# Adaptive-norm mLSTM layer followed by a gated mixture-of-experts feed-forward

A Trainium2 kernel in raw Bass, and a series of changes to it. Each change is traced through the code, then its result is given.

Five engine programs run in parallel and are ordered only by counted semaphores; each `body(b, ...)` does the expert products of row `b` while it finishes the mLSTM and routing of row `b + 1` and starts row `b + 2`. The printed slices imply `B` = 8, `T` = 512, `E` = 8 and `NU` = 2, so a row has `N` = 16 expert steps. In each step TensorE makes an up product in PSUM, VectorE clamps it and multiplies it by a gate into `hg` (counted by `s_hg`), the result is split into high and low parts, and TensorE accumulates the down product. ScalarE copies the next row's gates into `gate_rows`, and the sync engine broadcasts them by DMA into `gate_bc[b % 2]`, one copy per expert (except expert 0 of rows 0 and `B - 1`), counted per chunk of experts on `s_gbc[k]`. The prologue lets VectorE build the modulation columns `mods`: `s_mods` marks the shifts and scales, and `s_dve0` counts three stages that end with the two gate columns.

## The inputs

The reference program's inputs, by name, type and shape:

~~~text
L0_attn_x: float32 [8, 512, 128]
L0_attn_norm_w: float32 [128]
L0_attn_Wq: float32 [64, 128]
L0_attn_Wk: float32 [64, 128]
L0_attn_Wv: float32 [64, 128]
L0_attn_wi_w: float32 [1, 128]
L0_attn_wi_b: float32 [1]
L0_attn_wf_w: float32 [1, 128]
L0_attn_wf_b: float32 [1]
L0_attn_Wo: float32 [64, 128]
L0_attn_bo: float32 [64]
L0_attn_Wout: float32 [128, 64]
L0_ffn_Wr: float32 [128, 8]
L0_ffn_br: float32 [8]
L0_ffn_W1: float32 [8, 128, 256]
L0_ffn_b1: float32 [8, 256]
L0_ffn_W2: float32 [8, 256, 128]
L0_ffn_b2: float32 [8, 128]
L0_c: float32 [8, 128]
L0_wmod: float32 [128, 768]
~~~

## The kernel

This version passes the check below. Parts that the changes do not touch are left out, as marked.

~~~python
import concourse.bass as bass
from concourse import mybir
from contextlib import ExitStack
def adaln_mlstm_moe_kernel(
    nc: bass.Bass,
    x_in: bass.AP,
    norm_w: bass.AP,
    Wq: bass.AP,
    Wk: bass.AP,
    Wv: bass.AP,
    wi_w: bass.AP,
    wi_b: bass.AP,
    wf_w: bass.AP,
    wf_b: bass.AP,
    Wo: bass.AP,
    bo: bass.AP,
    Wout: bass.AP,
    Wr: bass.AP,
    br: bass.AP,
    W1: bass.AP,
    b1: bass.AP,
    W2: bass.AP,
# ... lines 23 to 26 left out
):
# ... lines 28 to 30 left out
    ALU = mybir.AluOpType
    ACT = mybir.ActivationFunctionType
    P = 128
    B, T, D = x_in.shape
    DH = Wq.shape[0]
    E = Wr.shape[1]
    FF = W1.shape[2]
    NT = T // P
    NU = FF // P
    N = E * NU
    LAG = 3
    NMOD = wmod.shape[1] // D
    LN_EPS, RMS_EPS = 1e-5, 1e-6
    SCALE = float(DH) ** -0.5
    FAR = 1e30
    NZ = DH + 2
    NVO = NZ + DH
    NS = DH + 1
    LO, LO2 = 32, 64
    GK = P
    R_C, R_B1, R_WI, R_WF, R_NORM, R_END = 0, B, B + E * NU, B + E * NU + 1, B + E * NU + 2, B + E * NU + 3
    WIDTH = [T - P * j for j in range(NT)]
    START = [sum(WIDTH[:j]) for j in range(NT)]
    NW = sum(WIDTH)
    CONSTS = 8 + E
    POOL_STEPS = (1, 8, 9, 10, 11, 12, 13, 14, 15)
    BEFORE_LAST_STEPS = (1, 8, 12, 13, 15)
    LAST_STEPS = (1, 4, 6, 8, 10, 12)
    WIDE_FILL = {8: 1, 9: 1, 10: 1, 11: 1, 12: 1, 13: 2}
    CHUNKS = ((0, 1), (1, 2), (2, 4), (4, E))
    ctx = ExitStack()
    with ctx:
        def sb(name, shape, dt=fp32):
            return ctx.enter_context(nc.sbuf_tensor(name, shape, dt))
        def sem(name):
            return ctx.enter_context(nc.semaphore(name))
        ident = sb("ident", [P, P])
        ones = sb("ones", [P, P])
        warm = sb("warm", [P, P])
        tri = sb("tri", [P, P])
        far = sb("far", [P, P])
        mean_col = sb("mean_col", [P, 1])
        neg_row = sb("neg_row", [1, T])
        iota_e = sb("iota_e", [P, E])
        minus_half = sb("minus_half", [P, NT])
        mask_e = sb("mask_e", [P, N, E])
        small_rows = sb("small_rows", [R_END, D])
        qk_raw = sb("qk_raw", [2 * DH, D])
        vo_raw = sb("vo_raw", [2 * DH, D])
        wout_raw = sb("wout_raw", [D, DH])
        wmod_sb = sb("wmod_sb", [D, NMOD * D])
        w1_raw = sb("w1_raw", [D, E, FF])
        w2_raw = sb("w2_raw", [P, E, NU, D])
        b2_raw = sb("b2_raw", [GK, D])
        wr_sb = sb("wr_sb", [D, E])
# ... lines 86 to 100 left out
        w1_lo = sb("w1_lo", [D, E, FF], fp32r)
        w2_hi = sb("w2_hi", [P, E, NU, D], fp32r)
        w2_lo = sb("w2_lo", [P, E, NU, D], fp32r)
        neg_b1 = sb("neg_b1", [P, N])
        b1_sel = sb("b1_sel", [P, N, LO2 + E])
        b2_parts3 = sb("b2_parts3", [GK, D], fp32r)
        x_all = sb("x_all", [P, B * T])
        h2_hi = sb("h2_hi", [D, 2 * T], fp32r)
        h2_lo = sb("h2_lo", [D, 2 * T], fp32r)
        gate_rows = sb("gate_rows", [LO2 + E, T])
        gateT = sb("gateT", [GK, 2 * T], fp32r)
        gate_bc = [sb(f"gate_bc{k}", [P, E, T]) for k in range(2)]
        stats = [sb(f"stats{k}", [P, NT, 6]) for k in range(2)]
        mv = [sb(f"mv{k}", [P, NT, 2]) for k in range(2)]
        var_eps = [sb(f"var_eps{k}", [P, NT]) for k in range(2)]
        rstd = [sb(f"rstd{k}", [P, NT]) for k in range(2)]
        xn = [sb(f"xn{k}", [P, NT, D]) for k in range(2)]
        hT = sb("hT", [D, T])
        h_ga = sb("h_ga", [D, T])
        sq = sb("sq", [D, T])
        ms_eps = sb("ms_eps", [P, NT])
        rms = sb("rms", [P, NT])
        rms2 = sb("rms2", [P, NT])
        rms_inv = sb("rms_inv", [P, NT])
        kk = sb("kk", [2 * DH, T], fp32r)
# ... lines 126 to 156 left out
        bank = [ctx.enter_context(nc.psum_tensor(f"bank{k}", [P, 512], fp32)) for k in range(8)]
        up_bank, b2_bank = bank[0:4], bank[4]
        bA, bB, bC = bank[5], bank[6], bank[7]
        s_small = sem("s_small")
        s_wqko = sem("s_wqko")
# ... lines 162 to 173 left out
        s_wT = sem("s_wT")
        s_cols = sem("s_cols")
        s_tanhc = sem("s_tanhc")
        s_silu = sem("s_silu")
        s_mod = sem("s_mod")
        s_proj = sem("s_proj")
        s_dve0 = sem("s_dve0")
        s_mods = sem("s_mods")
        s_diag = sem("s_diag")
        s_gab = sem("s_gab")
        s_wga = sem("s_wga")
        s_zero = sem("s_zero")
        s_warm = sem("s_warm")
        s_gz = sem("s_gz")
        s_mask0 = sem("s_mask0")
        s_b1 = sem("s_b1")
        s_b2w = sem("s_b2w")
        s_b2s = sem("s_b2s")
        s_b2z = sem("s_b2z")
        s_b2h = sem("s_b2h")
        s_b2l = sem("s_b2l")
        s_whi = sem("s_whi")
        s_wlo = sem("s_wlo")
        s_st = [sem(f"s_st{k}") for k in range(2)]
        s_mv = [sem(f"s_mv{k}") for k in range(2)]
# ... lines 199 to 244 left out
        s_ix = sem("s_ix")
        s_td = sem("s_td")
        s_te = sem("s_te")
        s_ts = sem("s_ts")
        s_g1 = sem("s_g1")
        s_g2 = sem("s_g2")
        s_gab2 = sem("s_gab2")
        s_gates = sem("s_gates")
        s_gT = sem("s_gT")
        s_grow = sem("s_grow")
        s_gfirstT = sem("s_gfirstT")
        s_gfirst = sem("s_gfirst")
        s_gbc = [sem(f"s_gbc{k}") for k in range(len(CHUNKS))]
        s_ghi = sem("s_ghi")
        s_glo = sem("s_glo")
        s_up = sem("s_up")
        s_hg = sem("s_hg")
        s_hghi = sem("s_hghi")
        s_lo_dve = sem("s_lo_dve")
        s_lo_pool = sem("s_lo_pool")
        s_dn = sem("s_dn")
        s_ysb = sem("s_ysb")
        s_yT = sem("s_yT")
        s_o = sem("s_o")
        s_out = sem("s_out")
        def vzo(j, start, stop):
            o = j % 2 * NVO
            return (bA, bB)[j // 2][:, o + start:o + stop]
        def gate_bank(start):
            return bank[3] if start else bB
        def y_banks(b):
            return ((bB, 0, T // 2), (bA, T // 2, T)) if b == B - 1 else ((bank[4], 0, T),)
        FIRST_GATE_BANK = {0: bank[4], B - 1: bA}
        block = ctx.enter_context(nc.Block())
        x_v = x_in.rearrange("b (j p) d -> b p j d", p=P)
        out_v = out.rearrange("b (j p) d -> b p j d", p=P)
        def row(ap, b):
            return ap[:, bass.ds(b * T, T)]
        def row2(ap, b):
            return ap[:, b % 2 * T:(b % 2 + 1) * T]
        def bcast(ap, n):
            return ap.unsqueeze(2).to_broadcast([ap.shape[0], ap.shape[1], n])
        def wait_apart(eng, of, value):
            eng.wait_ge(of, value)
        def pool_steps(b):
            return LAST_STEPS if b == B - 1 else BEFORE_LAST_STEPS if b == B - 2 else POOL_STEPS
        def los(b, n, by_pool):
            whole = sum(1 for r in range(b) for m in range(N) if (m in pool_steps(r)) == by_pool)
            return whole + sum(1 for m in range(n + 1) if (m in pool_steps(b)) == by_pool)
        def last_turns(body):
            body(B - 3, True, True, False, lambda n: True)
            body(B - 2, True, False, False, lambda n: True)
            body(B - 1, False, False, False, lambda n: n < N)
        @block.sync
        def _(sp):
            def load_x(b, n, of):
                sp.dma_start(x_all[:, b * T:(b + n) * T].rearrange("p (j d) -> p j d", j=n * NT),
                             x_v[b:b + n].rearrange("b p j d -> p b j d").rearrange("p b j d -> p (b j) d")).then_inc(of, 16)
            sp.dma_start(small_rows[R_C:R_C + B, :], c_in).then_inc(s_small, 16)
            sp.dma_start(small_rows[R_B1:R_WI, :], b1.rearrange("e (u f) -> (e u) f", f=P)).then_inc(s_small, 16)
            sp.dma_start(small_rows[R_WI:R_WF, :], wi_w).then_inc(s_small, 16)
            load_x(0, 1, s_x0)
            sp.dma_start(wout_raw[:, :], Wout).then_inc(s_wqko, 16)
            sp.dma_start(wmod_sb[:, :], wmod).then_inc(s_wmod, 16)
            load_x(1, 1, s_x_row1)
            sp.dma_start(wr_sb[:, :], Wr).then_inc(s_bc, 16)
            sp.dma_start(zb_bc[:, 0:1], wi_b.partition_broadcast(P)).then_inc(s_bc, 16)
            sp.dma_start(zb_bc[:, 1:2], wf_b.partition_broadcast(P)).then_inc(s_bc, 16)
            sp.dma_start(bo_bc[:, :], bo.partition_broadcast(P)).then_inc(s_bc, 16)
            sp.dma_start(br_bc[:, :], br.partition_broadcast(P)).then_inc(s_bc, 16)
            sp.dma_start(w1_raw[:, :, :], W1.rearrange("e h f -> h e f")).then_inc(s_w1, 16)
            sp.dma_start(w2_raw[:, :, :, :].rearrange("f e u h -> f (e u) h"),
                         W2.rearrange("e (u f) h -> f (e u) h", f=P)).then_inc(s_w2, 16)
            sp.dma_start(b2_raw[0:E, :], b2).then_inc(s_b2, 16)
            sp.dma_start(b2_raw[LO:LO + E, :], b2).then_inc(s_b2, 16)
            sp.dma_start(b2_raw[LO2:LO2 + E, :], b2).then_inc(s_b2, 16)
            load_x(2, B - 2, s_x_rest)
            def gates_out(b):
                if b >= 2:
                    sp.wait_ge(s_hg, (b - 1) * N)
                sp.wait_ge(s_grow, b + 1)
                for k, (lo, hi) in enumerate(CHUNKS):
                    if k == 0 and b in FIRST_GATE_BANK:
                        continue
                    for e in range(lo, hi):
                        sp.dma_start(gate_bc[b % 2][:, e, :], gate_rows[e:e + 1, :].unsqueeze(1).to_broadcast([1, P, T])).then_inc(s_gbc[k], 16)
            gates_out(0)
            for b in range(B):
                if b + 1 < B:
                    gates_out(b + 1)
                halves = y_banks(b)
                for k, (bank_, c0, c1) in enumerate(halves):
                    sp.wait_ge(s_o, b + 1 + k)
                    sp.dma_start(out_v[b, :, c0 // P:c1 // P, :],
                                 row(x_all, b)[:, c0:c1].rearrange("p (j d) -> p j d", d=D)).then_inc(s_out, 16)
            sp.wait_ge(s_out, 16 * (B + 1))
        @block.gpsimd
        def _(pool):
# ... lines 343 to 363 left out
            def norm(k, b, first=False):
                wait_apart(pool, s_mv[k], b + 1)
                g.tensor_scalar(var_eps[k][:, :], mv[k][:, :, 1], LN_EPS, None, ALU.add).then_inc(s_ve[k], 1)
                if k == 0 and not first:
                    wait_apart(pool, s_xT, b)
                g.tensor_tensor(xn[k][:, :, :], row(x_all, b).rearrange("p (j d) -> p j d", j=NT),
                                bcast(mv[k][:, :, 0], D), ALU.subtract).then_inc(s_xc[k], 1)
                pool.wait_ge(s_ve[k], b + 1)
                g.tensor_tensor(rstd[k][:, :], var_eps[k][:, :], minus_half[:, :], ALU.pow).then_inc(s_rs[k], 1)
                pool.wait_ge(s_xc[k], b + 1)
                wait_apart(pool, s_rs[k], b + 1)
                g.tensor_tensor(xn[k][:, :, :], xn[k][:, :, :], bcast(rstd[k][:, :], D), ALU.mult).then_inc(s_xn[k], 1)
            def body(b, end, start, ahead, live, opening=False):
                m1, m2 = b + 1, b + 2
                for t in range(LAG, N + LAG):
                    if t == 7 and end:
                        norm(1, m1)
                    if t == 8 and start:
                        pool.wait_ge(s_mse, m2 + 1)
                        g.tensor_tensor(rms[:, :], ms_eps[:, :], minus_half[:, :], ALU.pow).then_inc(s_rms, 1)
                    if t == (11 if opening else 9 if b == -2 else 5) and ahead:
                        norm(0, b + 3)
                    if t == 10 and end:
# ... lines 387 to 397 left out
            g.affine_select(out=mask_e[:, :, :], in_=mask_e[:, :, :], compare_op=ALU.not_equal, fill=1.0, base=0,
                            pattern=[[1, E], [0, NU], [-1, E]], channel_multiplier=0).then_inc(s_mask0, 1)
            body(-2, False, True, True, lambda n: False)
            body(-1, True, True, True, lambda n: n >= N, opening=True)
            for b in range(B - 3):
                body(b, True, True, True, lambda n: True)
            last_turns(body)
        @block.scalar
        def _(act):
            a = nc.scalar
            act.dma_start(small_rows[R_WF:R_NORM, :], wf_w).then_inc(s_small, 16)
            act.dma_start(small_rows[R_NORM:R_END, :], norm_w.rearrange("(a n) -> a n", a=1)).then_inc(s_small, 16)
            act.dma_start(qk_raw[0:DH, :], Wq).then_inc(s_wqko, 16)
            act.dma_start(qk_raw[DH:2 * DH, :], Wk).then_inc(s_wqko, 16)
            act.wait_ge(s_cols, 1)
            a.activation(tanh_c[:, :], cols[:, R_C:R_C + B], ACT.Tanh, scale=0.5).then_inc(s_tanhc, 1)
            act.wait_ge(s_mods, 1)
            def weights(p, j):
                last = a.activation(ew[:, START[j]:START[j] + P], mb[:, j, :], ACT.Exp, bias=a_col[:, j:j + 1], scale=-1.0)
                if j < NT - 1:
                    last = a.activation(ew[:, START[j] + P:START[j] + WIDTH[j]], bB[:, P * (j + 1):T],
                                        ACT.Exp, bias=a_col[:, j:j + 1], scale=-1.0)
                last.then_inc(s_E, 1)
            def body(b, end, start, ahead, live, weights_hi=False, opening=False):
                m1, m2 = b + 1, b + 2
                for t in range(LAG, N + LAG):
                    if t == 10 and end:
                        a.activation(row2(h2_hi, m1), bC[:, :], ACT.Identity, bias=mods[:, 3, bass.ds(m1, 1)],
                                     scale=mods[:, 4, bass.ds(m1, 1)]).then_inc(s_h2hi, 1)
                    if t == 7 and start:
                        act.wait_ge(s_qk, m2 + 1)
                        a.activation(kk[DH:2 * DH, :], bB[DH:2 * DH, :], ACT.Copy)
                        a.activation(qq[0:DH, :], bB[0:DH, :], ACT.Copy).then_inc(s_qkT, 1)
                        act.wait_ge(s_qkT, m2 + 1)
                        a.activation(qz[DH:2 * DH, :], qq[0:DH, :], ACT.Copy).then_inc(s_qz, 1)
                    if live(t - 1):
                        k = (t - 1) % 4
                        act.wait_ge(s_hg, b * N + t)
                        a.activation(hg_hi[k][:, :], hg[k][:, :], ACT.Copy).then_inc(s_hghi, 1)
                    if t == N and (opening or b == B - 2):
                        act.wait_ge(s_gfirstT, sorted(FIRST_GATE_BANK).index(m1) + 1)
                        a.activation(gate_bc[m1 % 2][:, 0, :], FIRST_GATE_BANK[m1][:, :], ACT.Copy).then_inc(s_gfirst, 1)
                    if weights_hi and t == 7:
                        act.wait_ge(s_w1, 16)
                        a.activation(w1_hi[:, :, :], w1_raw[:, :, :], ACT.Copy).then_inc(s_whi, 1)
                        act.wait_ge(s_w2, 16)
                        a.activation(w2_hi[:, :, :, :], w2_raw[:, :, :, :], ACT.Copy).then_inc(s_whi, 1)
                    if t == 4 and end:
                        act.wait_ge(s_hhT, m1 + 1)
                        a.activation(hhT[:, :], bB[0:DH, :], ACT.Copy).then_inc(s_hhc, 1)
                    if t == 5 and start:
                        act.wait_ge(s_xT, m2 + 1)
                        a.activation(hT[:, :], bA[:, :], ACT.Identity, bias=mods[:, 0, bass.ds(m2, 1)],
                                     scale=mods[:, 1, bass.ds(m2, 1)]).then_inc(s_hT, 1)
                    if t == 6 and start:
                        a.activation(sq[:, :], bA[:, :], ACT.Square, bias=mods[:, 0, bass.ds(m2, 1)],
                                     scale=mods[:, 1, bass.ds(m2, 1)]).then_inc(s_sq, 1)
                    if t == 8 and start:
                        if m2 == 0:
                            act.wait_ge(s_dve0, 3)
                        a.activation(h_ga[:, :], hT[:, :], ACT.Copy, scale=mods[:, 2, bass.ds(m2, 1)]).then_inc(s_hga, 1)
                    if t == 9 and end:
                        act.wait_ge(s_x2T, m1 + 1)
                        a.activation(h2T[:, :], bC[:, :], ACT.Identity, bias=mods[:, 3, bass.ds(m1, 1)],
                                     scale=mods[:, 4, bass.ds(m1, 1)]).then_inc(s_h2, 1)
                    if t == 10 and start:
                        act.wait_ge(s_zo, m2 + 1)
                        a.activation(th[:, :, :], zo[:, :, :], ACT.Tanh, scale=0.5).then_inc(s_th, 1)
                    if t == 12 and end:
                        act.wait_ge(s_td, m1 + 1)
                        a.activation(top_e2[:, :], top_d[:, :], ACT.Exp).then_inc(s_te, 1)
                    if t == (N - 2 if start else N - 3) and end:
                        act.wait_ge(s_gT, m1 + 1)
                        if m1 >= 1:
                            for c, (lo, hi) in enumerate(CHUNKS):
                                if c or m1 > 1:
                                    act.wait_ge(s_gbc[c], 16 * (hi - lo) * (m1 if c else m1 - 1))
                            act.wait_ge(s_glo, m1)
                        a.activation(gate_rows[:, :], gate_bank(start)[0:LO2 + E, :], ACT.Copy).then_inc(s_grow, 1)
                    if start and t in (14, 15, 16):
                        if t == 14:
                            act.wait_ge(s_mask, m2 + 1)
                        if t == 16:
                            weights(m2, 3)
                        weights(m2, t - 14)
                    if t == (N if opening else N - 1) and end:
                        act.wait_ge(s_grow, m1 + 1)
                        a.activation(row2(gateT, m1)[0:LO2 + E, :], gate_rows[:, :], ACT.Copy).then_inc(s_ghi, 1)
                if live(N - 1):
                    for k, (y, c0, c1) in enumerate(y_banks(b)):
                        act.wait_ge(s_dn, b * N + N + k)
                        a.activation(y_sb[:, c0:c1], y[:, c0:c1], ACT.Copy, scale=mods[:, 5, bass.ds(b, 1)]).then_inc(s_ysb, 1)
            body(-2, False, True, True, lambda n: False, weights_hi=True)
# ... lines 491 to 494 left out
        @block.vector
        def _(dve):
            v = nc.vector
            def norm_stats(k, b):
                for j in range(NT):
                    last = v.bn_stats(stats[k][:, j, :], x_all[:, bass.ds(b * T + j * P, P)])
                last.then_inc(s_st[k], 1)
            def norm_aggr(k, b):
                wait_apart(dve, s_st[k], b + 1)
                for j in range(NT):
                    last = v.bn_aggr(mv[k][:, j, :], stats[k][:, j, :])
                last.then_inc(s_mv[k], 1)
            v.memset(warm[:, :], 0.0).then_inc(s_warm, 1)
            v.memset(gates[:, :, :], 0.0).then_inc(s_gz, 1)
            v.memset(gateT[:, :].bitcast(fp32), 0.0).then_inc(s_zero, 1)
            dve.wait_ge(s_colsT, 1)
            v.tensor_copy(cols[:, :], bank[0][:, 0:R_END]).then_inc(s_cols, 1)
            dve.wait_ge(s_tanhc, 1)
            v.scalar_tensor_tensor(silu_c[:, :], tanh_c[:, :], 1.0, cols[:, R_C:R_C + B], ALU.add, ALU.mult).then_inc(s_silu, 1)
            dve.wait_ge(s_x0, 16)
            norm_stats(0, 0)
            norm_aggr(0, 0)
            dve.wait_ge(s_wT, 1)
            nw = cols[:, R_NORM:R_NORM + 1]
            v.tensor_scalar(wqk[:, :], bank[1][:, 0:2 * DH], nw, SCALE, ALU.mult, ALU.mult)
            v.tensor_scalar(wvzo[:, 0:DH], bank[2][:, 0:DH], nw, None, ALU.mult)
            v.tensor_scalar(wvzo[:, DH:NZ], cols[:, R_WI:R_WF + 1], nw, None, ALU.mult)
            v.tensor_scalar(wvzo[:, NZ:NVO], bank[2][:, DH:2 * DH], nw, None, ALU.mult)
            v.tensor_copy(woutT[:, :], bank[3][0:DH, 0:D]).then_inc(s_proj, 1)
            dve.wait_ge(s_mod, 1)
            md = bank[4][:, 0:NMOD * B].rearrange("p (m b) -> p m b", m=NMOD)
            for m in (3, 0):
                v.tensor_scalar(mods[:, m, :], md[:, m, :], 0.5, None, ALU.mult)
                last = v.tensor_scalar(mods[:, m + 1, :], md[:, m + 1, :], 0.5, 1.0, ALU.mult, ALU.add)
            last.then_inc(s_mods, 1)
            for n, m in enumerate((2, 5)):
                v.tensor_scalar(sign_g[:, n, :], md[:, m, :], 0.0, 1.0, ALU.is_ge, ALU.mult)
                v.tensor_scalar(mods[:, m, :], md[:, m, :], 0.5, 0.25, ALU.mult, ALU.max)
                last = v.tensor_scalar(mag_g[:, n, :], md[:, m, :], -0.5, 0.25, ALU.mult, ALU.max)
            last.then_inc(s_dve0, 1)
            dve.wait_ge(s_dve0, 1)
            v.tensor_scalar(sign_g[:, :, :], sign_g[:, :, :], 2.0, -1.0, ALU.mult, ALU.add)
            v.tensor_tensor(mag_g[:, 0, :], mag_g[:, 0, :], mods[:, 2, :], ALU.max)
            v.tensor_tensor(mag_g[:, 1, :], mag_g[:, 1, :], mods[:, 5, :], ALU.max).then_inc(s_dve0, 1)
            dve.wait_ge(s_dve0, 2)
            v.tensor_tensor(mods[:, 2, :], sign_g[:, 0, :], mag_g[:, 0, :], ALU.mult)
            v.tensor_tensor(mods[:, 5, :], sign_g[:, 1, :], mag_g[:, 1, :], ALU.mult).then_inc(s_dve0, 1)
            dve.wait_ge(s_const, CONSTS)
            def row_diag():
                dve.wait_ge(s_dve0, 3)
                v.tensor_tensor(diag_ga[:, :, :], ident[:, :].unsqueeze(1).to_broadcast([P, B, D]),
                                bcast(mods[:, 2, :], D), ALU.mult).then_inc(s_diag, 1)
            def row_weights():
                dve.wait_ge(s_gab, 2)
                for n in range(2):
                    v.scalar_tensor_tensor(wout_ga[:, 4 * n:4 * n + 4, :],
                                           bank[n][0:DH, :].rearrange("p (b d) -> p b d", b=4), 0.5,
                                           woutT[:, :].unsqueeze(1).to_broadcast([DH, 4, D]),
                                           ALU.mult, ALU.mult).then_inc(s_wga, 1)
            def b1_parts():
                dve.wait_ge(s_mask0, 3)
                v.tensor_scalar(neg_b1[:, :], cols[:, R_B1:R_WI], -1.0, None, ALU.mult)
                for o in (0, LO, LO2):
                    last = v.tensor_tensor(b1_sel[:, :, o:o + E], mask_e[:, :, :], bcast(cols[:, R_B1:R_WI], E), ALU.mult)
                last.then_inc(s_b1, 1)
            def b2_sums():
                dve.wait_ge(s_b2w, 1)
                dve.wait_ge(s_b2, 48)
                for o in (0, LO, LO2):
                    last = v.tensor_tensor(b2_raw[o:o + E, :], b2_raw[o:o + E, :], b2_bank[o:o + E, 0:D], ALU.add)
                last.then_inc(s_b2s, 1)
            def b2_split():
                v.memset(b2_parts3[:, :].bitcast(fp32), 0.0).then_inc(s_b2z, 1)
                dve.wait_ge(s_b2z, 1)
                dve.wait_ge(s_b2s, 1)
                for o in (0, LO, LO2):
                    last = v.tensor_copy(b2_parts3[o:o + E, :], b2_raw[o:o + E, :])
                last.then_inc(s_b2h, 1)
                dve.wait_ge(s_b2h, 1)
                v.tensor_tensor(b2_parts3[LO2:LO2 + E, :], b2_raw[LO2:LO2 + E, :], b2_parts3[LO2:LO2 + E, :].bitcast(fp32),
                                ALU.subtract).then_inc(s_b2l, 1)
            def weights_lo(n, q):
                raw, hi, lo = ((w1_raw, w1_hi, w1_lo), (w2_raw, w2_hi, w2_lo))[n]
                dve.wait_ge(s_whi, n + 1)
                v.tensor_tensor(lo[:, 2 * q:2 * q + 2], raw[:, 2 * q:2 * q + 2], hi[:, 2 * q:2 * q + 2].bitcast(fp32),
                                ALU.subtract).then_inc(s_wlo, 1)
            def scores_times_weights(m, j):
                src = (bC[:, 0:T], bA[:, 0:WIDTH[1]], bC[:, 0:WIDTH[2]], bA[:, WIDTH[1]:T])[j]
                dve.wait_ge(s_E, m * NT + (1, 2, 4, 3)[j])
                dve.wait_ge(s_S, m * NT + (1, 3, 4, 3)[j])
                w = ew[:, START[j]:START[j] + WIDTH[j]]
                v.tensor_tensor(w, w, src, ALU.mult).then_inc(s_P, 1)
            def out_rows(b):
                for k, (y, c0, c1) in enumerate(y_banks(b)):
                    dve.wait_ge(s_yT, b + 1 + k)
                    x_row = row(x_all, b)[:, c0:c1]
                    src = bank[4] if k else bC
                    v.tensor_tensor(x_row, x_row, src[:, 0:c1 - c0], ALU.add).then_inc(s_o, 1)
            def body(b, end, start, ahead, live, first=False, opening=False):
                m1, m2 = b + 1, b + 2
                def middle(t):
                    if end:
# ... lines 597 to 602 left out
                        if t == 11:
                            dve.wait_ge(s_lgp, m1 + 1)
                            v.tensor_tensor(lg[:, :, :], bC[:, 0:NT * E].rearrange("p (j e) -> p j e", j=NT),
                                            br_bc[:, :].unsqueeze(1).to_broadcast([P, NT, E]), ALU.add).then_inc(s_lg, 1)
                        if t == 12:
                            dve.wait_ge(s_mx, m1 + 1)
# ... lines 609 to 630 left out
                def after(t):
# ... lines 632 to 651 left out
                    if end and t == 13:
# ... lines 653 to 657 left out
                        dve.wait_ge(s_gab2, m1 + 1)
                        v.tensor_tensor(gates3, gate_a[:, :, :].unsqueeze(2).to_broadcast([P, NT, 3, E]),
                                        gate_b[:, :, :].unsqueeze(2).to_broadcast([P, NT, 3, E]), ALU.add).then_inc(s_gates, 1)
                    if start:
                        if t == 7:
# ... lines 663 to 682 left out
                        if t == 11:
                            dve.wait_ge(s_F, m2 + 1)
                            v.tensor_tensor(a_col[:, :], zg[:, :, 0], bA[:, F0:F0 + NT], ALU.subtract).then_inc(s_a, 1)
                        if t == (13 if opening else 12):
                            dve.wait_ge(s_aT, m2 + 1)
                            v.tensor_tensor_scan(m_row[0:1, :], bA[0:1, :], neg_row[0:1, :], -3e38, ALU.max, ALU.max).then_inc(s_M, 1)
                        if t == 13:
                            dve.wait_ge(s_Mb, m2 + 1)
                            v.tensor_tensor(mb[:, :, :], bB[:, :].rearrange("p (j t) -> p j t", j=NT),
                                            far[:, :].unsqueeze(1).to_broadcast([P, NT, P]), ALU.add).then_inc(s_mask, 1)
                        if t in (14, 15):
                            scores_times_weights(m2, t - 14)
# ... lines 695 to 700 left out
                for t in range(LAG, N + LAG):
                    if b == B - 1 and t == LAG + 1:
                        out_rows(b - 1)
                    if opening and t == N:
                        scores_times_weights(m2, 3)
                        scores_times_weights(m2, 2)
                    if live(t):
                        n, k = t % N, t % 4
                        own = b if t < N else b + 1
                        if n < NU and own in FIRST_GATE_BANK:
                            dve.wait_ge(s_gfirst, sorted(FIRST_GATE_BANK).index(own) + 1)
                        elif n == 0:
                            dve.wait_ge(s_gbc[0], 16 * own)
                        elif n in [NU * lo for lo, hi in CHUNKS]:
                            c = [NU * lo for lo, hi in CHUNKS].index(n)
                            dve.wait_ge(s_gbc[c], 16 * (CHUNKS[c][1] - CHUNKS[c][0]) * (own + 1))
                        dve.wait_ge(s_up, b * N + (t + 1))
                        v.scalar_tensor_tensor(hg[k][:, :], up_bank[n % 4][:, :], neg_b1[:, n:n + 1],
                                               gate_bc[own % 2][:, n // NU, :], ALU.max, ALU.mult).then_inc(s_hg, 1)
                    if t == N + 1 and end:
                        dve.wait_ge(s_ghi, m1 + 1)
                        v.tensor_tensor(row2(gateT, m1)[LO:LO + E, :], gate_rows[LO:LO + E, :],
                                        row2(gateT, m1)[LO:LO + E, :].bitcast(fp32), ALU.subtract).then_inc(s_glo, 1)
                    if start or t not in (12, 13):
                        middle(t)
                    if live(t - 1) and (t - 1) % N not in pool_steps(b):
                        k = (t - 1) % 4
                        dve.wait_ge(s_hghi, b * N + t)
                        v.tensor_tensor(hg_lo[k][:, :], hg[k][:, :], hg_hi[k][:, :].bitcast(fp32), ALU.subtract).then_inc(s_lo_dve, 1)
                    if start or t not in (12, 13):
                        after(t)
                    if end and not start and t == 11:
# ... lines 733 to 741 left out
                    if first and t in (10, 11, 13, 17):
                        weights_lo(0, (10, 11, 13, 17).index(t))
                    if opening and t in (4, 6):
                        weights_lo(1, t - 4)
# ... lines 746 to 762 left out
            vz = [k[:, 0:2 * NVO].rearrange("p (j n) -> p j n", j=2) for k in (bA, bB)]
            iota_b = iota_e[:, :].unsqueeze(1).to_broadcast([P, NT, E])
            dve.wait_ge(s_bc, 80)
            dve.wait_ge(s_x_row1, 16)
            body(-2, False, True, True, lambda n: False, first=True)
            dve.wait_ge(s_x_rest, 16)
            body(-1, True, True, True, lambda n: n >= N, opening=True)
            for b in range(B - 3):
                body(b, True, True, True, lambda n: True)
            last_turns(body)
        @block.tensor
        def _(pe):
            t_ = nc.tensor
            def warm_up(n):
                for _ in range(n):
                    t_.matmul(bank[6][:, 0:P], warm[:, :], warm[:, :], start=True, stop=True)
            pe.wait_ge(s_warm, 1)
            warm_up(6)
            pe.wait_ge(s_const, 3)
            pe.wait_ge(s_small, 80)
            t_.transpose(bank[0][:, 0:R_END], small_rows[:, :], ident[0:R_END, 0:R_END]).then_inc(s_colsT, 1)
            warm_up(4)
            pe.wait_ge(s_wqko, 48)
            pe.wait_ge(s_wvo, 32)
            t_.transpose(bank[1][:, 0:2 * DH], qk_raw[:, :], ident[:, :])
            t_.transpose(bank[2][:, 0:2 * DH], vo_raw[:, :], ident[:, :])
            t_.transpose(bank[3][0:DH, 0:D], wout_raw[:, :], ident[:, :]).then_inc(s_wT, 1)
            warm_up(4)
            pe.wait_ge(s_silu, 1)
            pe.wait_ge(s_wmod, 16)
            for m in range(NMOD):
                last = t_.matmul(bank[4][:, m * B:(m + 1) * B], wmod_sb[:, m * D:(m + 1) * D], silu_c[:, :], start=True, stop=True)
            last.then_inc(s_mod, 1)
            pe.wait_ge(s_proj, 1)
            pe.wait_ge(s_const, CONSTS)
            def row_weights(n):
                pe.wait_ge(s_diag, 1)
                t_.matmul(bank[n][:, :], ones[:, :], diag_ga[:, 4 * n:4 * n + 4, :].rearrange("p b d -> p (b d)"),
                          start=True, stop=True).then_inc(s_gab, 1)
            def scores(j, dst):
                t_.matmul(dst, kk[:, j * P:(j + 1) * P], qq[:, j * P:T], start=True, stop=False)
                t_.matmul(dst, kk[:, j * P:(j + 1) * P], qz[:, j * P:T], start=False, stop=True).then_inc(s_S, 1)
            def chain(b, end, start, t):
# ... lines 806 to 846 left out
                if start:
                    if t == 11:
# ... lines 849 to 851 left out
                        F = bA[:, F0:F0 + NT]
# ... lines 853 to 881 left out
            def keep_busy(n):
                for _ in range(n):
                    t_.matmul(bank[3][:, 0:P], ident[:, :], ones[:, :], start=True, stop=True)
            def keep_busy_wide(n):
                for _ in range(n):
                    t_.matmul(bank[3][:, :], ident[:, :], w1_raw[:, 0:2, :].rearrange("p e f -> p (e f)"), start=True, stop=True)
            def b2_products(n0, n1):
                pe.wait_ge(s_b1, 1)
                pe.wait_ge(s_w2, 16)
                for n in range(n0, n1):
                    last = t_.matmul(b2_bank[0:LO2 + E, 0:D], b1_sel[:, n, :], w2_raw[:, n // NU, n % NU, :],
                                     start=n == 0, stop=n == N - 1)
                if n1 == N:
                    last.then_inc(s_b2w, 1)
            def first_gates(b):
                pe.wait_ge(s_grow, b + 1)
                t_.matmul(FIRST_GATE_BANK[b][:, :], ones[0:1, :], gate_rows[0:1, :], start=True, stop=True).then_inc(s_gfirstT, 1)
            def y_transposes(b):
                for k, (y, c0, c1) in enumerate(y_banks(b)):
                    pe.wait_ge(s_ysb, b + 1 + k)
                    dst = bank[4] if k else bC
                    for c in range(c0, c1, P):
                        last = t_.transpose(dst[:, c - c0:c - c0 + P], y_sb[:, c:c + P], ident[:, :])
                    last.then_inc(s_yT, 1)
            def body(b, end, start, ahead, live, first=False, opening=False):
                for t in range(LAG, N + LAG):
# ... lines 908 to 919 left out
                    if live(t):
# ... lines 921 to 926 left out
                        if t == N and not opening:
                            pe.wait_ge(s_h2lo, own + 1)
                        if b * N + t >= 4:
                            pe.wait_ge(s_hg, b * N + (t - 3))
                        if t == N - 1 and end and start:
                            pe.wait_ge(s_grow, b + 2)
                        w_hi, w_lo = (w[:, e, u * P:(u + 1) * P] for w in (w1_hi, w1_lo))
                        hx, hl, dst = row2(h2_hi, own), row2(h2_lo, own), up_bank[n % 4][:, :]
# ... lines 935 to 937 left out
                    if live(t - LAG):
# ... lines 939 to 945 left out
                        if n == 0 and b in FIRST_GATE_BANK:
                            pe.wait_ge(s_gfirst, sorted(FIRST_GATE_BANK).index(b) + 1)
                        for part, (y, c0, c1) in enumerate(y_banks(b)):
                            t_.matmul(y[:, c0:c1], w_hi, hg_hi[k][:, c0:c1], start=n == 0, stop=False)
# ... lines 950 to 1002 left out
_INS = ["L0_attn_x", "L0_attn_norm_w", "L0_attn_Wq", "L0_attn_Wk", "L0_attn_Wv", "L0_attn_wi_w", "L0_attn_wi_b",
        "L0_attn_wf_w", "L0_attn_wf_b", "L0_attn_Wo", "L0_attn_bo", "L0_attn_Wout", "L0_ffn_Wr", "L0_ffn_br",
        "L0_ffn_W1", "L0_ffn_b1", "L0_ffn_W2", "L0_ffn_b2", "L0_c", "L0_wmod"]
def kernel(**inputs):
# ... lines 1007 to 1012 left out
    for name in _INS:
        a = _np.ascontiguousarray(inputs[name])
        arrays[f"in_{name}_dram"] = a
        args.append(nc.dram_tensor(f"in_{name}_dram", a.shape, _mybir.dt.from_np(a.dtype), kind="ExternalInput").ap())
    shape = inputs["L0_attn_x"].shape
    args.append(nc.dram_tensor("out_0_dram", shape, _mybir.dt.float32, kind="ExternalOutput").ap())
# ... lines 1019 to 1022 left out
~~~

## The check

Each version is built for the chip and then run in the instruction-level simulator with its race detector on. The run must end, and the outputs must be finite and agree with the reference within bounds. A version can fail by a data race (a PSUM bank conflict among them), a semaphore race, a deadlock, NaN or inf, wrong values, a read of memory that it has not written, or a refusal by the build. The simulator fills memory that was never written with NaN and refuses most reads of bytes that still belong to an earlier tile.

## Change 1, to the kernel above

~~~diff
--- before.py
+++ after.py
@@ -110,6 +110,7 @@
         gate_rows = sb("gate_rows", [LO2 + E, T])
         gateT = sb("gateT", [GK, 2 * T], fp32r)
         gate_bc = [sb(f"gate_bc{k}", [P, E, T]) for k in range(2)]
+        gates_d = nc.dram_tensor("gates_d", [B, E * T], fp32).ap()
         stats = [sb(f"stats{k}", [P, NT, 6]) for k in range(2)]
         mv = [sb(f"mv{k}", [P, NT, 2]) for k in range(2)]
         var_eps = [sb(f"var_eps{k}", [P, NT]) for k in range(2)]
@@ -254,6 +255,7 @@
         s_grow = sem("s_grow")
         s_gfirstT = sem("s_gfirstT")
         s_gfirst = sem("s_gfirst")
+        s_gst = sem("s_gst")
         s_gbc = [sem(f"s_gbc{k}") for k in range(len(CHUNKS))]
         s_ghi = sem("s_ghi")
         s_glo = sem("s_glo")
@@ -320,14 +322,16 @@
             sp.dma_start(b2_raw[LO2:LO2 + E, :], b2).then_inc(s_b2, 16)
             load_x(2, B - 2, s_x_rest)
             def gates_out(b):
+                sp.wait_ge(s_grow, b + 1)
+                sp.dma_start(gates_d[b].rearrange("(e t) -> e t", e=E), gate_rows[0:E, :]).then_inc(s_gst, 16)
                 if b >= 2:
                     sp.wait_ge(s_hg, (b - 1) * N)
-                sp.wait_ge(s_grow, b + 1)
+                sp.wait_ge(s_gst, 16 * (b + 1))
                 for k, (lo, hi) in enumerate(CHUNKS):
                     if k == 0 and b in FIRST_GATE_BANK:
                         continue
-                    for e in range(lo, hi):
-                        sp.dma_start(gate_bc[b % 2][:, e, :], gate_rows[e:e + 1, :].unsqueeze(1).to_broadcast([1, P, T])).then_inc(s_gbc[k], 16)
+                    sp.dma_start(gate_bc[b % 2][:, lo:hi, :].rearrange("p e t -> p (e t)"),
+                                 gates_d[b, lo * T:hi * T].partition_broadcast(P)).then_inc(s_gbc[k], 16)
             gates_out(0)
             for b in range(B):
                 if b + 1 < B:
@@ -469,9 +473,7 @@
                     if t == (N - 2 if start else N - 3) and end:
                         act.wait_ge(s_gT, m1 + 1)
                         if m1 >= 1:
-                            for c, (lo, hi) in enumerate(CHUNKS):
-                                if c or m1 > 1:
-                                    act.wait_ge(s_gbc[c], 16 * (hi - lo) * (m1 if c else m1 - 1))
+                            act.wait_ge(s_gst, 16 * m1)
                             act.wait_ge(s_glo, m1)
                         a.activation(gate_rows[:, :], gate_bank(start)[0:LO2 + E, :], ACT.Copy).then_inc(s_grow, 1)
                     if start and t in (14, 15, 16):
@@ -712,8 +714,7 @@
                         elif n == 0:
                             dve.wait_ge(s_gbc[0], 16 * own)
                         elif n in [NU * lo for lo, hi in CHUNKS]:
-                            c = [NU * lo for lo, hi in CHUNKS].index(n)
-                            dve.wait_ge(s_gbc[c], 16 * (CHUNKS[c][1] - CHUNKS[c][0]) * (own + 1))
+                            dve.wait_ge(s_gbc[[NU * lo for lo, hi in CHUNKS].index(n)], 16 * (own + 1))
                         dve.wait_ge(s_up, b * N + (t + 1))
                         v.scalar_tensor_tensor(hg[k][:, :], up_bank[n % 4][:, :], neg_b1[:, n:n + 1],
                                                gate_bc[own % 2][:, n // NU, :], ALU.max, ALU.mult).then_inc(s_hg, 1)
~~~

The change stores `gate_rows` to a new DRAM tensor `gates_d` under `s_gst`, broadcasts each chunk from there in one DMA, and makes ScalarE wait on `s_gst` in place of `s_gbc` before rewriting `gate_rows`. Two things are to be checked: whether every read of `gate_rows` has ended before ScalarE rewrites it, and whether `s_gbc[k]` reaches `16 * (own + 1)` only once row `own`'s chunk has landed.

`gate_rows` has four printed readers. The sync engine's store adds 16 to `s_gst` when it lands. VectorE's subtraction raises `s_glo`, and stands behind `s_ghi`, the completion of ScalarE's copy into `gateT`. `first_gates(0)` is covered by ScalarE's wait on `s_gfirstT` in the opening body, and `first_gates(B - 1)` reads the last row, which no rewrite follows. Before writing row `m1`, ScalarE waits for `s_gst` at `16 * m1` and `s_glo` at `m1`. Rows 0 to `m1 - 1` make exactly `m1` stores, and row `m1`'s own store needs the rewrite's `s_grow`. Every read has ended.

Each chunk now gets one DMA of 16 per row, so rows 0 to `own` sum to `16 * (own + 1)`; chunk 0 skips row 0 and is awaited at `16 * own`. Row `own + 1` could add early only with its gates written. ScalarE writes them at step 14, or 13 when `start` is false, after `act.wait_ge(s_hg, b * N + t)`. Those 13 or 14 `hg` instructions include n = 0, 2, 4 and 8, which stand behind VectorE's chunk waits. At `16 * (own + 1)` the count therefore holds landed copies only.

Verdict: it passes the check.

Result: the version passed the check.

## Change 2, on top of change 1

~~~diff
--- before.py
+++ after.py
@@ -66,7 +66,6 @@
             return ctx.enter_context(nc.semaphore(name))
         ident = sb("ident", [P, P])
         ones = sb("ones", [P, P])
-        warm = sb("warm", [P, P])
         tri = sb("tri", [P, P])
         far = sb("far", [P, P])
         mean_col = sb("mean_col", [P, 1])
@@ -184,7 +183,6 @@
         s_gab = sem("s_gab")
         s_wga = sem("s_wga")
         s_zero = sem("s_zero")
-        s_warm = sem("s_warm")
         s_gz = sem("s_gz")
         s_mask0 = sem("s_mask0")
         s_b1 = sem("s_b1")
@@ -416,6 +414,7 @@
             act.wait_ge(s_cols, 1)
             a.activation(tanh_c[:, :], cols[:, R_C:R_C + B], ACT.Tanh, scale=0.5).then_inc(s_tanhc, 1)
             act.wait_ge(s_mods, 1)
+            act.wait_ge(s_dve0, 3)
             def weights(p, j):
                 last = a.activation(ew[:, START[j]:START[j] + P], mb[:, j, :], ACT.Exp, bias=a_col[:, j:j + 1], scale=-1.0)
                 if j < NT - 1:
@@ -506,7 +505,6 @@
                 for j in range(NT):
                     last = v.bn_aggr(mv[k][:, j, :], stats[k][:, j, :])
                 last.then_inc(s_mv[k], 1)
-            v.memset(warm[:, :], 0.0).then_inc(s_warm, 1)
             v.memset(gates[:, :, :], 0.0).then_inc(s_gz, 1)
             v.memset(gateT[:, :].bitcast(fp32), 0.0).then_inc(s_zero, 1)
             dve.wait_ge(s_colsT, 1)
@@ -774,21 +772,14 @@
         @block.tensor
         def _(pe):
             t_ = nc.tensor
-            def warm_up(n):
-                for _ in range(n):
-                    t_.matmul(bank[6][:, 0:P], warm[:, :], warm[:, :], start=True, stop=True)
-            pe.wait_ge(s_warm, 1)
-            warm_up(6)
             pe.wait_ge(s_const, 3)
             pe.wait_ge(s_small, 80)
             t_.transpose(bank[0][:, 0:R_END], small_rows[:, :], ident[0:R_END, 0:R_END]).then_inc(s_colsT, 1)
-            warm_up(4)
             pe.wait_ge(s_wqko, 48)
             pe.wait_ge(s_wvo, 32)
             t_.transpose(bank[1][:, 0:2 * DH], qk_raw[:, :], ident[:, :])
             t_.transpose(bank[2][:, 0:2 * DH], vo_raw[:, :], ident[:, :])
             t_.transpose(bank[3][0:DH, 0:D], wout_raw[:, :], ident[:, :]).then_inc(s_wT, 1)
-            warm_up(4)
             pe.wait_ge(s_silu, 1)
             pe.wait_ge(s_wmod, 16)
             for m in range(NMOD):
~~~

The change removes the buffer `warm`, its memset, `s_warm` and the `warm_up` matmuls into `bank[6]`, and makes ScalarE wait for `s_dve0` to reach 3 right after `s_mods`. Two things are to be checked: whether no later instruction relies on what `warm_up` left in `bank[6]`, and whether VectorE brings `s_dve0` to 3 without needing anything ScalarE issues after the new wait.

`warm` holds zeros, so the deleted matmuls put zeros into `bank[6][:, 0:P]`, 128 of 512 columns, and raised no semaphore. `bank[6]` is `bB`. ScalarE reads `bB[0:DH, :]` behind `act.wait_ge(s_qk, m2 + 1)` and VectorE reads `bB[:, :]` behind `dve.wait_ge(s_Mb, m2 + 1)`. Both cover all 512 columns, so TensorE products must supply 384 that `warm_up` never touched. The last row's output sum opens with `start=n == 0`. The same step code reads `bB` again for each later row, when earlier products and not zeros stand in it, so none of these reads can rest on the deleted zeros. The increment of `s_warm` leaves together with its wait.

ScalarE already stopped at `act.wait_ge(s_mods, 1)`, so everything VectorE needs up to that increment is available without later ScalarE work; its `s_tanhc` activation stands above the wait. From `s_mods` onward VectorE raises `s_dve0` after the two-trip loop, waits for 1, raises it after the `mag_g` maxima, waits for 2, and raises it with the write of `mods[:, 5, :]`. That is three increments, and the only waits between are on `s_dve0` itself. ScalarE passes with nothing owed to VectorE.

Verdict: it passes the check.

Result: the version passed the check.

## Change 3, to the kernel above

~~~diff
--- before.py
+++ after.py
@@ -712,8 +712,7 @@
                         elif n == 0:
                             dve.wait_ge(s_gbc[0], 16 * own)
                         elif n in [NU * lo for lo, hi in CHUNKS]:
-                            c = [NU * lo for lo, hi in CHUNKS].index(n)
-                            dve.wait_ge(s_gbc[c], 16 * (CHUNKS[c][1] - CHUNKS[c][0]) * (own + 1))
+                            dve.wait_ge(s_gbc[[NU * lo for lo, hi in CHUNKS].index(n)], 16 * (own + 1))
                         dve.wait_ge(s_up, b * N + (t + 1))
                         v.scalar_tensor_tensor(hg[k][:, :], up_bank[n % 4][:, :], neg_b1[:, n:n + 1],
                                                gate_bc[own % 2][:, n // NU, :], ALU.max, ALU.mult).then_inc(s_hg, 1)
~~~

The change sets VectorE's wait on `s_gbc` for the chunks after the first to `16 * (own + 1)`, without the factor for the chunk's width. Two things are to be checked: whether that count implies that all of the chunk's copies into `gate_bc` for row `own` have landed, and whether ScalarE's own waits on `s_gbc` still hold `gate_rows` until every broadcast has read it.

For each expert of a chunk `gates_out` issues one DMA ending `.then_inc(s_gbc[k], 16)`. Widths are 1, 1, 2 and 4, so after rows 0 to `own` the last three chunks stand at 16, 32 and 64 times `own + 1`. VectorE now waits for `16 * (own + 1)` on all three. Chunk 1 still matches. At row 0, n = 4, it waits for 16 on `s_gbc[2]` while two copies, experts 2 and 3, will bring 32.

By the Trainium skill's DMA page only the full sum shows that all transfers sharing a semaphore have landed. Either copy can supply the 16, so the slice of `gate_bc[0]` read at n = 4 can still be unwritten when the wait passes. Row 1's target of 32 is even met by row 0's two copies alone. The wait on chunk 2 is a semaphore race; chunk 3 at n = 8 repeats it later.

ScalarE's waits keep the width: `16 * (hi - lo) * (m1 if c else m1 - 1)`, that is 16, 32 and 64 on chunks 1 to 3 before row 1. `gate_rows` stays held until every broadcast has read it, but that guards the source, not VectorE's reads.

Verdict: it fails with a semaphore race.

Result: the version failed with a semaphore race.

~~~text
SemaphoreRace: DVE (I-1338) waits for semaphore $205 s_gbc2 >= 16, which can be met by SP (I-72) (incremented it to 16) and also by SP (I-73) (incremented it to 32): on hardware the wait may pass after either.
~~~

## Change 4, on top of change 1

~~~diff
--- before.py
+++ after.py
@@ -457,8 +457,6 @@
                         a.activation(sq[:, :], bA[:, :], ACT.Square, bias=mods[:, 0, bass.ds(m2, 1)],
                                      scale=mods[:, 1, bass.ds(m2, 1)]).then_inc(s_sq, 1)
                     if t == 8 and start:
-                        if m2 == 0:
-                            act.wait_ge(s_dve0, 3)
                         a.activation(h_ga[:, :], hT[:, :], ACT.Copy, scale=mods[:, 2, bass.ds(m2, 1)]).then_inc(s_hga, 1)
                     if t == 9 and end:
                         act.wait_ge(s_x2T, m1 + 1)
~~~

The change removes ScalarE's wait for `s_dve0` to reach 3 before the first `h_ga` activation. Two things are to be checked: whether another chain of waits orders VectorE's final write of `mods[:, 5, :]` before the `y_sb` activations that scale by it, and whether one orders its final write of `mods[:, 2, :]` before the first `h_ga` activation reads it.

VectorE's write of `mods[:, 5, :]` stands in its prologue, ahead of every `hg` instruction in `body`. The Trainium skill's PSUM page gives VectorE a strict FIFO queue. Row 0's `y_sb` activations come after the step loop of `body(0, ...)`, in which ScalarE passes `act.wait_ge(s_hg, b * N + t)` up to 18. Those `hg` completions follow the write, so the column is final for `y_sb`.

The first `h_ga` activation runs at `t == 8` of `body(-2, ...)`, where `m2` is 0 and `live` is false, so no wait on `s_hg` precedes it. ScalarE's waits up to there are `s_cols`, `s_mods`, `s_xT`, `s_qk`, its own `s_qkT`, and the loads `s_w1` and `s_w2`. `s_xT` and `s_qk` report the transposed row and the q/k product, whose VectorE inputs `mv` and `wqk` are written before `s_mods` is raised.

After the instruction that raises `s_mods`, VectorE issues six instructions in the two-trip loop and three more; the tenth writes `mods[:, 2, :]` finally. No printed wait that ScalarE has passed covers that tenth instruction, and `h_ga` takes `scale=mods[:, 2, bass.ds(m2, 1)]`. Write and read of `mods` are unordered: a data race.

Verdict: it fails with a data race.

Result: the version failed with a data race.

~~~text
RaceCondition: Single-core race (core 0)
READ(mods) without proper synchronization with prior op WRITE(mods) which is DVE instruction #32, but this READ is only synchronized with DVE instructions through #22.
Prior Instruction I-1075 : DVE TensorTensor wait:S[s_dve0]>=2 out=[dt.float32@mods_set+16:[[48, 128], [1, 8]]] in=[dt.float32@sign_g_set:[[16, 128], [1, 8]], dt.float32@mag_g_set:[[16, 128], [1, 8]]] op=AluOpType.mult 
Current Instruction I-510 : ACT Activation out=[dt.float32@h_ga_set:[[512, 128], [1, 512]]] in=[dt.float32@hT_set:[[512, 128], [1, 512]], 0, dt.float32@mods_set+16:[[48, 128], [1, 1]], 0] func=ActivationFunctionType.Copy  update:S[s_hga]++1
~~~
